# A change to a kernel

A Trainium2 kernel in raw Bass. Each change is traced through the code before it is run; then its result is given, and at the end why.

## The inputs

From the reference program:

~~~python
kernel_name = 'mk_seq_postln_d1_jaxref_r8_17b564'
~~~

The reference program's inputs, by name, type and shape:

~~~text
L0_attn_x: float32 [16, 512, 128]
L0_attn_Wz: float32 [128, 256]
L0_attn_Win: float32 [128, 648]
L0_attn_Wzg: float32 [256, 512]
L0_attn_Wout: float32 [512, 128]
L0_attn_dt_bias: float32 [8]
L0_attn_A_log: float32 [8]
L0_attn_D_param: float32 [8]
L0_ffn_P_w: float32 [64, 128]
L0_ffn_U1: float32 [12, 64]
L0_ffn_U2: float32 [12, 64]
L0_ffn_U3: float32 [12, 64]
L0_ffn_W1: float32 [12, 512, 128]
L0_ffn_W2: float32 [12, 128, 512]
L0_ffn_b2: float32 [12, 128]
~~~

## The kernel

This version passes the check below. Parts that the changes do not touch are left out, as marked.

~~~python
from contextlib import ExitStack
import numpy as np
import concourse.bass as bass
from concourse import mybir
F32 = mybir.dt.float32
F32R = mybir.dt.float32r
I32 = mybir.dt.int32
U32 = mybir.dt.uint32
ALU = mybir.AluOpType
ACT = mybir.ActivationFunctionType
AX = mybir.AxisListType
P = 128
D = 128
NB, T = 16, 512
NC = T // P
H, HD, NS = 8, 64, 64
NQ = H // 2
DI = H * HD
DZ = 2 * D
NK = DZ // P
E, TOPK = 12, 3
HID = 512
NH = HID // P
NG = E * D // T
EG = E // NG
NR = 3
# ... lines 27 to 29 left out
LOG_EXP = "natural_log_exp_and_others"
# ... lines 31 to 53 left out
class Batch:
    def __init__(self, reg, off):
        self.reg, self.off = reg, off
    def prev(self):
        return Batch(self.reg, self.off - 1)
    def index(self):
        if self.reg is None:
            return self.off
        return self.reg + self.off if self.off else self.reg
class Product:
    def __init__(self, sem, name, n, step=1, start=0, less=0):
        self.sem, self.name, self.n, self.step, self.start, self.less = sem, name, n, step, start, less
        self.done = 0
def layer_program(nc, x, Wz, Win, Wzg, Wout, dt_bias, A_log, D_param, P_w, U1T, U2T, U3T, W1T, W2T, b2, out):
    ctx = ExitStack()
    with ctx:
        def sb(name, shape, dt=F32):
            return ctx.enter_context(nc.sbuf_tensor(name, shape, dt))
# ... lines 72 to 79 left out
        wx_hi, wx_lo = sb("wx_hi", [P, DI], F32R), sb("wx_lo", [P, DI], F32R)
# ... lines 81 to 83 left out
        ident = sb("ident", [P, P])
        ident_c = ident[:, :].unsqueeze(1).to_broadcast([P, NC, P])
        strict_r = sb("strict_r", [P, P], F32R)
        x_in = sb("x_in", [P, NC, D])
        xT = sb("xT", [P, T])
        halves_at = nc.sbuf_base
        xT_hi, xT_lo = sb("xT_hi", [P, T], F32R), sb("xT_lo", [P, T], F32R)
        S_wide = nc.alloc_sbuf_tensor_at("S_wide", [P, 2, 2, NQ * HD], F32, offset=halves_at)
        BT, CT = sb("BT", [P, T]), sb("CT", [P, T])
        B_tok = sb("B_tok", [P, NC, NS])
        Xd = sb("Xd", [P, NC, DI])
# ... lines 95 to 100 left out
        pw, ut = S[0:P_w.shape[0], 0, 0:D], S[0:P_w.shape[0], 0, D:2 * D]
# ... lines 102 to 105 left out
        dt_s = sb("dt_s", [P, 6, NC * H])
        silu = Wt[:, 0, :].rearrange("p (k t) -> p k t", k=NK)
        strict = zg[:, 0, 0:P]
# ... lines 109 to 133 left out
        delta, a_rows = sb("delta", [P, NC, H]), sb("a_rows", [P, H, NC])
        a = a_rows[:, :, :].rearrange("p h c -> p c h")
        a_parts, a_sums = sb("a_parts", [P, 2, NC, H], F32R), sb("a_sums", [P, 2, NC, H])
        a_hi, a_lo = a_parts[:, 0], a_parts[:, 1]
        ends = sb("ends", [P, (NC - 1) * H])
        total = sb("total", [P, NC * NQ])
        wbdt = sb("wbdt", [P, NS + H])
        eps = sb("eps", [P, 1])
        one, one_r = sb("one", [P, 1]), sb("one_r", [P, 1], F32R)
        router = sb("router", [P, NR * E])
        iota_i, iota_e = sb("iota_i", [P, E], I32), sb("iota_e", [P, E])
        bias_b, neg_a, d_b = sb("bias_b", [P, H]), sb("neg_a", [P, H]), sb("d_b", [P, H])
        xb = [ctx.enter_context(nc.psum_tensor(f"mix_bank{n}", [P, T], F32)) for n in range(NX)]
        hb = [ctx.enter_context(nc.psum_tensor(f"exp_bank{n}", [P, T], F32)) for n in range(NH)]
        rb = ctx.enter_context(nc.psum_tensor("turn_bank", [P, T], F32))
        unit = ctx.enter_context(nc.psum_tensor("unit_bank", [P, T], F32))
        prods = {}
# ... lines 151 to 157 stand in the diff
            ps_yw=NQ, ps_ys=NQ, gated=NQ, ps_out=1, v=1,
            ln1_v=6, ln1_s=2, x1=1, ps_x1T=1, x1T=1, ps_lg=1, lg=1, rt_v=8, rt_s=1, dw=1, ps_dwT=1, dwT=1, dw3T=1, dw3=2,
            ps_h=E - 1, ps_h_full=NH, gelu=NH,
            gelu_hi=NH, gelu_lo=NH // 2, gelu_lo_v=NH // 2, ps_b2=1, acc=1,
# ... lines 162 to 167 stand in the diff
        product("xw", E, less=2)
        product("xw_hi", E + 1, less=1)
        product("xw_lo", E + 1, less=1)
        for part, steps in (("endA", 6), ("endC", 5), ("endB", 5)):
            product(part + "_v", steps, 1, NB - 1)
            product(part + "_s", 2, 1, NB - 1)
            product(part + "_o", 1, 1, NB - 1)
            product(part + "_stored", 1, 16, NB - 1)
        product("x_in", 1, 16)
        product("stored", 1, 16)
        product("dw_out", 1, 16)
        product("rates_out", 2, 16)
        for n in range(2):
            product(f"row_in{n}", E // 2, 16, less=2 - n)
            product(f"seg_in{n}", H // 2, 16, 1)
            product(f"ctd_in{n}", NQ, 16)
# ... lines 184 to 190 stand in the diff
            v = (b.off - p.start) * p.n * p.step + ((p.n if k is None else k) - p.less) * p.step
            seen = waited.setdefault(id(eng), {})
            if (b.reg is None and v <= 0) or seen.get(name, -10**9) >= v:
                return
            seen[name] = v
            eng.wait_ge(p.sem, v if b.reg is None else b.reg * (p.n * p.step) + v)
            if eng is SP:
                alone(SP)
        def alone(eng):
            eng.nop(nofuse=True)
        def sig(name, ins):
            p = prods[name]
            p.done += 1
            ins.then_inc(p.sem, p.step)
        def link(eng, name, b, ins, count):
# ... lines 206 to 208 left out
        def mm3(ps, pairs, start=True, stop=True, before=lambda j: None, onto=False):
# ... lines 210 to 220 left out
        def mix_bank(b, use):
            if (b.off, use) in START_BANK:
                if (b.off, use) in START_FREE:
                    name, off, k = START_FREE[b.off, use]
                    wait(nc.tensor, name, Batch(None, off), k)
                return bank_of(use, b)
            n, before = mix_number(b.off, use), None
            for i in range(max(b.off - 1, 0), b.off + 1):
                for u in MIX_USES if i else MIX_FIRST:
                    if (i, u[0]) == (b.off, use):
                        break
                    if mix_number(i, u[0]) == n and (i, u[0]) not in START_BANK and not (i < 2 and u[0] == "dwT"):
                        before = u, Batch(None, i)
# ... lines 234 to 241 left out
        def first(b):
            return b.reg is None and b.off == 0
        def bank_of(use, b):
            if (b.off, use) in START_BANK:
                return (hb + [rb] + xb)[START_BANK[b.off, use]]
# ... lines 247 to 253 stand in the diff
        def round_rest(n, src, hi, lo):
            DVE.tensor_copy(hi, src).then_inc(sems["chain"], 1)
            DVE.wait_ge(sems["chain"], n)
            DVE.tensor_tensor(lo, src, hi.bitcast(F32), ALU.subtract).then_inc(sems["cast"], 1)
        def setup(eng):
            if eng is SP:
                SP.dma_start(x_in[:, :, :], x[0].rearrange("(c p) d -> p c d", p=P)).then_inc(prods["x_in"].sem, 16)
                SP.dma_start(st_win, Win[:, :]).then_inc(sems["win"], 16)
                SP.dma_start(st_wz, Wz[:, :]).then_inc(sems["wz"], 16)
                SP.dma_start(bias_b[:, :], dt_bias.partition_broadcast(P)).then_inc(sems["decay_par"], 16)
                SP.dma_start(neg_a[:, :], A_log.partition_broadcast(P)).then_inc(sems["decay_par"], 16)
                SP.dma_start(d_b[:, :], D_param.partition_broadcast(P)).then_inc(sems["decay_par"], 16)
                SP.dma_start(st_wzg, Wzg.rearrange("(k p) n -> p k n", p=P)).then_inc(sems["wzg"], 16)
                SP.wait_ge(sems["pad"], 5)
                SP.dma_start(dA_dram.rearrange("h (c t) -> (h c) t", t=P), cum_t[0:H * NC, :]).then_inc(sems["zero"], 16)
                SP.dma_start(pw, P_w[:, :]).then_inc(sems["small"], 16)
                for r, u in enumerate((U1T, U2T, U3T)):
                    SP.dma_start(ut[:, r * E:(r + 1) * E], u[:, :]).then_inc(sems["small"], 16)
                load_w(SP, range(RING))
                SP.dma_start(acc[:, :, :], x_rows(Batch(None, 1))).then_inc(sems["x_first"], 16)
            if eng is PO:
                PO.memset(ident[:, :], 0.0).then_inc(sems["ident"], 1)
                PO.wait_ge(sems["ident"], 1)
                PO.affine_select(out=ident[:, :], in_=ident[:, :], compare_op=ALU.not_equal, fill=1.0, base=0,
                                 pattern=[[-1, P]], channel_multiplier=1).then_inc(sems["ident"], 1)
                PO.memset(eps[:, :], LN_EPS).then_inc(sems["eps"], 1)
                PO.memset(wbdt[:, :], 0.0).then_inc(sems["pad"], 1)
                PO.memset(ut, 0.0).then_inc(sems["pad"], 1)
                PO.memset(rows[:, :], 0.0).then_inc(sems["pad"], 1)
                PO.memset(BT[:, :], 0.0).then_inc(sems["pad"], 1)
                PO.memset(cum_t[:, :], 0.0).then_inc(sems["pad"], 1)
                for m in (one[:, :], strict):
                    PO.memset(m, 1.0).then_inc(sems["masks"], 1)
                PO.memset(dwpad[:, :, :].bitcast(F32), 0.0).then_inc(sems["masks"], 1)
                PO.iota(iota_i[:, :], pattern=[[1, E]], base=0, channel_multiplier=0).then_inc(sems["masks"], 1)
                PO.wait_ge(sems["masks"], 4)
# ... lines 290 to 295 stand in the diff
                DVE.tensor_copy(wbdt[:, 0:NS], st_win[:, 0:NS]).then_inc(sems["wbdt"], 1)
                DVE.tensor_copy(wbdt[:, NS:NS + H], st_win[:, 2 * NS:2 * NS + H]).then_inc(sems["wbdt"], 1)
            if eng is PE:
                PE.wait_ge(sems["ident"], 2)
            if eng is AC:
                AC.preload_act_table_set(LOG_EXP)
                AC.wait_ge(sems["pad"], 5)
        def setup_z(eng):
# ... lines 304 to 322 stand in the diff
                AC.activation(wzg_hi[:, :, :], st_wzg, ACT.Copy, scale=0.5).then_inc(sems["wzg_hi"], 1)
            if eng is DVE:
# ... lines 325 to 331 stand in the diff
        late_slot = (0, 1, 0, 1, 0, 4, 1, 0, 4, 1, 2, 3)
        late_stage = [acc[:, :, :].rearrange("p c d -> p (c d)"), x_in[:, :, :].rearrange("p c d -> p (c d)"),
                      seg_b[0][:, :], seg_b[1][:, :], x1T]
        def w_tile(k):
# ... lines 336 to 340 left out
        def w_stage(k):
            if k < N1:
                return fbuf[:, k % RING, :], sems[f"ring{k % RING}"], 16 * (k // RING + 1)
# ... lines 344 to 354 left out
        def load_w(eng, ks):
            for k in ks:
                at, landed, n = w_stage(k)
                if eng is SP:
                    old = w_before(k)
                    if old >= 0:
                        if old >= NHP:
                            SP.wait_ge(sems["w_hi"], old - NHP + 1)
                        SP.wait_ge(sems["w_lo1" if on_dve(old) else "w_lo0"], rests(old))
                        SP.wait_ge(landed, n - 16)
                    SP.dma_start(at, w_tile(k)[0]).then_inc(landed, 16)
        def split_w(eng, ks):
            for k in ks:
                _, hi, lo = w_tile(k)
                at, landed, n = w_stage(k)
                if k < NHP:
                    if eng is DVE:
                        DVE.wait_ge(landed, n)
                        DVE.tensor_copy(hi, at).then_inc(sems["w_hi_v"], 1)
                        DVE.wait_ge(sems["w_hi_v"], k + 1)
                elif eng is AC:
                    AC.wait_ge(landed, n)
                    AC.copy(hi, at).then_inc(sems["w_hi"], 1)
                if eng is (DVE if on_dve(k) else PO):
                    if k >= NHP:
                        eng.wait_ge(sems["w_hi"], k - NHP + 1)
                    eng.tensor_tensor(lo, at, hi.bitcast(F32), ALU.subtract).then_inc(sems["w_lo1" if on_dve(k) else "w_lo0"], 1)
        def load_b2(eng):
            if eng is PO:
                wait(PO, "state", Batch(None, 0))
# ... lines 385 to 391 left out
        def split_b2():
# ... lines 393 to 395 left out
            for n in range(2):
                ins = DVE.tensor_copy(both(slice(0, P))[:, n], St[:, :])
            ins.then_inc(sems["b2_cut"], 1)
            DVE.wait_ge(sems["b2_cut"], 1)
            DVE.tensor_tensor(St[lo, :], St[lo, :], both(lo)[:, 0].bitcast(F32), ALU.subtract).then_inc(sems["b2_cut"], 1)
            DVE.wait_ge(sems["b2_cut"], 2)
            for n in range(2):
                ins = DVE.tensor_copy(both(lo)[:, n], St[lo, :])
            ins.then_inc(sems["b2_cut"], 1)
        def first_weights_ready(eng, k=N1 - 1):
# ... lines 406 to 409 left out
        def second_weights_ready(eng):
            if eng in (PE, AC, DVE):
                eng.wait_ge(sems["w_lo0"], rests(LAST_P))
                eng.wait_ge(sems["w_lo1"], rests(NW - 1))
# ... lines 414 to 422 stand in the diff
        def router_product(eng):
# ... lines 424 to 434 stand in the diff
                    PE.wait_ge(sems["x_first"], 16)
                else:
                    wait(PE, "x_in", b)
                xs = acc if early else x_in
                ps = mix_bank(b, "xT")
                for c in range(NC):
                    last = PE.transpose(ps[:, tok(c)], xs[:, c, :], ident[:, :])
                sig("ps_xT", last)
            if eng is AC:
                wait(AC, "ps_xT", b)
# ... lines 445 to 447 left out
                if 0 in parts:
                    AC.copy(xT_hi[:, :], bank_of("xT", b)[:, :])
                if 1 in parts:
                    sig("xT", AC.copy(xT[:, :], bank_of("xT", b)[:, :]))
            if eng is DVE:
                wait(DVE, "xT", b)
                wait(DVE, "ps_X" if early else "ps_yw", b.prev())
                full = bank_of("xT", b)[:, :] if early else xT[:, :]
                sig("xT_lo", DVE.tensor_tensor(xT_lo[:, :], full, xT_hi[:, :].bitcast(F32), ALU.subtract))
        def mix_dt(eng, b):
            if eng is PE:
                wait(PE, "xT", b)
                ps = mix_bank(b, "dtB")
                for c in range(NC):
                    last = PE.matmul(ps[:, c * P:c * P + NS + H], xT[:, tok(c)], wbdt[:, :], start=True, stop=True)
                sig("ps_dtB", last)
            ps = bank_of("dtB", b)[:, :].rearrange("p (c n) -> p c n", c=NC)
            e, u, den, one, m, q = (dt_s[:, n, :] for n in range(6))
            flat = delta[:, :, :].rearrange("p c h -> p (c h)")
# ... lines 467 to 475 stand in the diff
            if eng is AC:
                if table:
                    AC.preload_act_table_set(LOG_EXP)
                wait(AC, "dt_v", b, 4)
                sig("dt_s", AC.activation(e, e, ACT.Exp))
                wait(AC, "dt_v", b, 5)
                sig("dt_s", AC.activation(m, u, ACT.Ln))
            if eng is DVE and on is PO:
                wait(DVE, "dt_v", b, 8)
                sig("dt_q", DVE.reciprocal(q, den))
            if eng is on:
                n = [0 if 0 in parts else 4]
                def step(ins):
                    link(on, "dt_v", b, ins, n)
                    alone(on)
            if eng is on and 0 in parts:
                wait(on, "dt_raw", b)
                step(on.tensor_tensor(delta[:, :, :], delta[:, :, :], bias_b[:, :].unsqueeze(1).to_broadcast([P, NC, H]),
                                      ALU.add))
                step(on.tensor_scalar(e, flat, 0.0, None, ALU.min))
                step(on.tensor_scalar(flat, flat, 0.0, None, ALU.max))
                step(on.tensor_tensor(e, e, flat, ALU.subtract))
            if eng is on and 1 in parts:
                wait(on, "dt_s", b, 1)
                alone(on)
                step(on.tensor_scalar(u, e, 1.0, None, ALU.add))
                step(on.tensor_scalar(den, u, -1.0, None, ALU.add))
                step(on.tensor_scalar(one, den, 0.0, None, ALU.is_equal))
                step(on.tensor_tensor(den, den, one, ALU.add))
                if on is DVE:
                    sig("dt_q", DVE.reciprocal(q, den))
                wait(on, "dt_q", b)
                step(on.tensor_tensor(q, q, e, ALU.mult))
                wait(on, "dt_s", b, 2)
                step(on.tensor_tensor(q, q, m, ALU.mult))
                step(on.tensor_tensor(one, one, e, ALU.mult))
                step(on.tensor_tensor(q, q, one, ALU.add))
                step(on.tensor_tensor(flat, flat, q, ALU.add))
                wait(on, "ps_ends", b.prev())
                wait(on, "ps_dA", b.prev())
# ... lines 516 to 521 stand in the diff
                ps = mix_bank(b, "BC")
                sig("ps_BC", mm3(ps[:, :], [(wbc_hi[:, :], wbc_lo[:, :], xT_hi[:, :], xT_lo[:, :])]))
            if eng is AC:
                wait(AC, "ps_BC", b)
                wait(AC, "ps_G", b.prev())
                wait(AC, "ctd", b.prev())
                AC.copy(BT[0:NS, :], bank_of("BC", b)[0:NS, :])
                AC.copy(CT[0:NS, :], bank_of("BC", b)[NS:2 * NS, :])
                sig("BC", AC.copy(CT[NS:2 * NS, :], bank_of("BC", b)[NS:2 * NS, :]))
        def mix_load_next(eng, b):
            if eng is SP:
                wait(SP, "ps_xT", b)
                wait(SP, "x1", b)
                sig("x_in", SP.dma_start(x_in[:, :, :], x_rows(Batch(b.reg, b.off + 1))))
# ... lines 536 to 541 left out
        def mix_z(eng, b, ks=range(NK)):
            for k in ks:
                if eng is PE:
                    wait(PE, "xT_lo", b)
# ... lines 546 to 556 left out
        def mix_silu_split(eng, b, on=PO, ks=range(NK)):
            for k in ks:
                if eng is AC:
                    wait(AC, "silu", b, k + 1)
                    wait(AC, "ps_y", b.prev().prev())
                    sig("silu_hi", AC.copy(sp_hi[:, k, :], silu[:, k, :]))
                if eng is on:
                    wait(on, "silu_hi", b, k + 1)
                    sig("silu_lo", on.tensor_tensor(sp_lo[:, k, :], silu[:, k, :], sp_hi[:, k, :].bitcast(F32),
                                                    ALU.subtract))
        def mix_X(eng, b, cs, on=DVE):
            for c in cs:
                if eng is PE:
                    ps = mix_bank(b, f"X{c}")
                    sig("ps_X", mm3(ps[:, :], [(xT_hi[:, tok(c)], xT_lo[:, tok(c)], wx_hi[:, :], wx_lo[:, :])]))
                if eng is on:
                    wait(on, "ps_X", b, c + 1)
                    wait(on, "ps_yw", b.prev())
                    sig("Xd", (AC.copy if on is AC else DVE.tensor_copy)(Xd[:, c, :], bank_of(f"X{c}", b)[:, :]))
        def mix_zg(eng, b, ns=range(NQ)):
            for q in ns:
                if eng is PE:
                    ps = mix_bank(b, f"zg{q}")
                    w = slice(q * P, (q + 1) * P)
                    sig("ps_zg", mm3(ps[:, :], [(wzg_hi[:, k, w], wzg_lo[:, k, w], sp_hi[:, k, :], sp_lo[:, k, :])
                                                for k in range(NK)], before=lambda k: wait(PE, "silu_lo", b, k + 1)))
                if eng is AC:
                    wait(AC, "ps_zg", b, q + 1)
                    wait(AC, "ps_out", b.prev())
                    sig("zg", AC.copy(zg[:, q, :], bank_of(f"zg{q}", b)[:, :]))
        R1 = slice(0, H * NC)
        def mix_rates(eng, b, start=True, row_first=False):
            if eng is PE:
                wait(PE, "a_split", b)
                ps = mix_bank(b, "rates")
                sig("ps_dA", PE.transpose(ps[R1, 0:P], a_rows[:, :, :].rearrange("p h c -> p (h c)"), ident[:, :]))
            if eng is AC:
                wait(AC, "ps_ends", b)
                wait(AC, "ecum", b.prev())
                wait(AC, "rates_out", b.prev())
                sig("dA", AC.activation(dA_t[R1, :], bank_of("rates", b)[R1, 0:P], ACT.Exp))
            if eng is DVE:
                wait(DVE, "dA", b)
                wait(DVE, "ends", b.prev())
                parts = bank_of("rates", b)[:, P:2 * P].rearrange("p (k x n) -> p k n x", k=2, x=2)
                sig("end_sum", DVE.tensor_reduce(a_sums[:, :, :, :].rearrange("p k c h -> p k (c h)"), parts, AX.X, ALU.add))
                wait(DVE, "rates_out", b.prev())
                sig("ecum", DVE.tensor_tensor_scan(cum_t[R1, :], dA_t[R1, :], one[R1, :].to_broadcast([H * NC, P]),
                                                   1.0, ALU.mult, ALU.mult))
            if eng is SP:
                rates_out(b, 0)
                rates_out(b, 1)
                if row_first:
                    expert_row(SP, b.prev(), 1)
                rates_back(b)
                if start:
                    start_rows(eng, b)
# ... lines 614 to 640 left out
        def mix_scores(eng, b):
            if eng is PE:
                wait(PE, "BC", b)
                ps = mix_bank(b, "G")
                for c in range(NC):
                    last = PE.matmul(ps[:, tok(c)], BT[:, tok(c)], CT[:, tok(c)], start=True, stop=True)
                sig("ps_G", last)
            if eng is AC:
                wait(AC, "ps_G", b)
                wait(AC, "G_dt", b.prev())
                sig("Gm", AC.copy(Gm[:, :, :].rearrange("p c t -> p (c t)"), bank_of("G", b)[:, :]))
        def mix_ends(eng, b):
            if eng is PE:
                wait(PE, "a_split", b)
# ... lines 655 to 668 left out
            if eng is PO:
                wait(PO, "ends", b)
                flat = delta[:, 0:NC - 1, :].rearrange("p c h -> p (c h)")
# ... lines 672 to 675 left out
                for c in range(NC - 1):
                    wait(PO, "Xd", b, c + 1)
# ... lines 678 to 736 left out
        def mix_score_step(eng, b, h):
            G = Gh[h % 2]
# ... lines 739 to 747 left out
        def mix_score_skip(eng, b, h):
            G = Gh[h % 2]
            if eng is DVE:
                wait(DVE, "G_dt", b, h + 1)
                flat = G[:, :, :].rearrange("p c t -> p (c t)")
                sig("G_skip", DVE.scalar_tensor_tensor(flat, unit[:, :], d_b[:, h:h + 1], flat, ALU.mult, ALU.add))
        def mix_decay(eng, b, h):
# ... lines 755 to 768 left out
            if eng is PO:
                wait(PO, "scan", b, h + 1)
                wait(PO, "G_dt" if first(b) else "G_skip", b, h + 1)
                sig("W", PO.tensor_tensor(W, W, Gh[h % 2][:, :, :].rearrange("p c t -> p (c t)"), ALU.mult))
        def mix_from_start(eng, b, q):
            if eng is DVE:
                wait(DVE, f"ctd_in{q % 2}", b, 2 * (q // 2 + 1))
                wait(DVE, "BC", b)
                if first(b):
                    DVE.wait_ge(sems["C_bank"], 1)
                sig("ctd", DVE.tensor_tensor(ctd[:, q % 2, :], ctd[:, q % 2, :], (rb if first(b) else CT)[:, P:T], ALU.mult))
        def skip_tables(eng):
            if eng is PO:
                PO.wait_ge(sems["decay_par"], 48)
                for n in range(2):
                    PO.tensor_tensor(row_b[n][:, :].rearrange("p (h t) -> p h t", h=NC),
                                     ident_c,
                                     d_b[:, n * NC:(n + 1) * NC].unsqueeze(2).to_broadcast([P, NC, P]),
                                     ALU.mult).then_inc(sems["diag"], 1)
        def mix_y_skip(eng, b, q):
            if eng is PE:
                ps = mix_bank(b, f"y{q}")
                PE.wait_ge(sems["diag"], 2)
                wait(PE, "Xd", b)
# ... lines 793 to 824 left out
        def mix_y_pair(eng, b, q, parts=(0, 1)):
# ... lines 826 to 840 left out
        def mix_out(eng, b):
            if eng is PE and first(b):
                ps = mix_bank(b, "out")
                wait(PE, "ctd", b)
                for bank, cs in ((ps, (0, 1)), (rb, (2, 3))):
# ... lines 846 to 850 left out
                    if bank is ps:
                        last.then_inc(sems["out_half"], 1)
# ... lines 853 to 861 left out
            if eng is DVE and first(b):
                DVE.wait_ge(sems["out_half"], 1)
                wait(DVE, "x_in", b)
                for k, (bank, cs) in enumerate(((bank_of("out", b), slice(0, 2)), (rb, slice(2, 4)))):
                    if k:
                        wait(DVE, "ps_out", b)
                    add = DVE.tensor_tensor(x_in[:, cs, :], bank[:, :].rearrange("p (c d) -> p c d", c=NC)[:, cs, :], x_in[:, cs, :], ALU.add)
# ... lines 869 to 876 stand in the diff
                wait(DVE, "ps_out", b)
                wait(DVE, "x_in", b)
                sig("v", DVE.tensor_tensor(x_in[:, :, :], bank_of("out", b)[:, :].rearrange("p (c d) -> p c d", c=NC),
                                           x_in[:, :, :], ALU.add))
        def norm_stats(eng, b, pre, src, cs=range(NC), left=None):
            half_var = nrm[:, 0, cs[0]:cs[-1] + 1]
            if eng is DVE:
                n = [0]
                for c in cs if left is None else left:
                    last = DVE.bn_stats(st6[:, c, :], src[:, c, :])
                link(DVE, pre + "_v", b, last, n)
                alone(DVE)
# ... lines 889 to 892 left out
        def norm_root(eng, b, pre, cs=range(NC)):
            lnv, r0 = (nrm[:, k, cs[0]:cs[-1] + 1] for k in range(1, 3))
            if eng is AC:
                if first(b):
                    AC.wait_ge(sems["eps"], 1)
# ... lines 898 to 901 left out
        def norm_apply(eng, b, pre, src, dst, done, before_write, cs=range(NC)):
# ... lines 903 to 922 left out
        def route_stats(eng, b, table=True):
# ... lines 924 to 942 left out
        def route_logits(eng, b, on=AC):
# ... lines 944 to 1003 left out
        def spread_weight(eng, b, e):
            if eng is PE:
                PE.wait_ge(sems["dw0"], 1)
                if e < 2:
                    wait(PE, "zg", Batch(None, 1), 3 - e)
# ... lines 1009 to 1013 left out
            if eng is AC:
                AC.wait_ge(sems["spread"], 3)
                AC.copy(wide[0], spread_bank[e][:, :]).then_inc(sems["weight0"], 1)
        def weigh_hidden(b, hcs):
            DVE.wait_ge(sems["weight0"], 1)
            wait(DVE, "ps_h", b, 1)
            for hc in hcs:
                DVE.tensor_tensor(hb[hc][:, :], hb[hc][:, :], wide[0], ALU.mult).then_inc(sems["scaled"], 1)
        def weigh_input(b, e):
# ... lines 1023 to 1026 left out
            ins = DVE.tensor_tensor(wide[e % 2], spread_bank[e][:, :], x1T, ALU.mult)
            if e == 1:
                ins.then_inc(sems["xw1"], 1)
            else:
                sig("xw", ins)
        def first_split(eng, b, e):
            at, src = (e + 2) % NH, wide[1] if e else rb[:, :]
# ... lines 1034 to 1088 left out
        def expert_split(eng, b, e, parts=(0, 1)):
# ... lines 1090 to 1092 left out
            for k, (n, cols) in enumerate(pieces):
                if k not in parts:
                    continue
                if eng is AC:
# ... lines 1097 to 1103 left out
                    elif e >= 2 and (b.reg is not None or b.off < NB - 1):
                        wait(AC, "ps_zg", Batch(b.reg, b.off + 1))
# ... lines 1106 to 1111 left out
        def expert_in(eng, b, e):
            if eng is PE:
                hi, lo = in_halves(b, e)
                wait(PE, "xw_lo", b, e + 2)
                for hc in hidden(b) if e == E - 1 else range(NH):
# ... lines 1117 to 1119 left out
                    if first(b) and e == 0:
                        wait(PE, *(("Xd", Batch(None, 1), 3), ("Xd", Batch(None, 1), 3), ("Xd", Batch(None, 1), 4), ("lg", b))[hc])
# ... lines 1122 to 1134 left out
        def expert_gelu(eng, b, part=range(NH), rest=True):
# ... lines 1136 to 1157 left out
        def last_gelu(eng, b):
            order = hidden(b)
            for i, k in enumerate(order):
                g, hi, lo = zg[:, k, :], sp_hi[:, k, :], sp_lo[:, k, :]
                if eng is AC:
# ... lines 1163 to 1165 left out
                    if i == NH - 1:
                        wait(AC, "gelu", b)
                        AC.copy(hi, g).then_inc(sems["end_hi_s"], 1)
                if eng is DVE:
                    if i < NH - 1:
                        wait(DVE, "ps_h", b, E - 2 if i < 2 else E - 1)
                        wait(DVE, "gelu", b, i + 1)
                        DVE.tensor_copy(hi, g).then_inc(sems["end_hi"], 1)
                        DVE.wait_ge(sems["end_hi"], i + 1)
                    else:
                        wait(DVE, "ps_h_full", b)
                        DVE.wait_ge(sems["end_hi_s"], 1)
                    DVE.tensor_tensor(lo, g, hi.bitcast(F32), ALU.subtract).then_inc(sems["end_lo"], 1)
        def first_last_out(b):
# ... lines 1180 to 1182 left out
            def high(i):
                k = order[i]
                if i < NH - 1:
                    PE.wait_ge(sems["end_hi"], i + 1)
                else:
                    PE.wait_ge(sems["end_hi_s"], 1)
                PE.matmul(ps, sp_hi[:, k, tok(0)], w2_hi[:, k, cols], start=i == 0, stop=False)
                PE.matmul(ps, sp_hi[:, k, tok(0)], w2_lo[:, k, cols], start=False, stop=False)
            def low(i):
                k = order[i]
                PE.wait_ge(sems["end_lo"], i + 1)
# ... lines 1194 to 1202 left out
        def last_out(eng, b):
# ... lines 1204 to 1206 left out
            if eng is PE:
                wait(PE, "comb", b, (m - NH) // NG * (E + 1) + ((m - NH) % NG + 1) * EG)
                wait(PE, "acc", b)
                for half in range(2):
# ... lines 1211 to 1214 left out
                    if half == 0:
                        last.then_inc(sems["half"], 1)
                    else:
                        sig("ps_y", last)
            if eng is DVE:
                DVE.wait_ge(sems["half"], 1)
# ... lines 1221 to 1249 left out
        def expert_out(eng, b, c, gs=range(NG)):
# ... lines 1251 to 1306 left out
        def body(eng, b, front_next, norm_before=True):
# ... lines 1308 to 1328 left out
            if not norm_before and eng is PE:
                wait(PE, "dw3T", p)
                wait(PE, "Xd", b, 4)
            if not norm_before and eng is AC:
                wait(AC, "xw", p, 3)
                AC.copy(unit[:, :].rearrange("p (c t) -> p c t", c=NC), ident_c).then_inc(sems["unit"], 1)
            if not norm_before:
                split_w(eng, [N1 + 3])
            if not norm_before and eng is DVE:
                DVE.wait_ge(sems["unit"], 1)
# ... lines 1339 to 1401 left out
            if not norm_before:
                for n in range(2):
                    if eng is SP:
                        wait(SP, "scan", b, H - 1 + n)
# ... lines 1406 to 1462 left out
            if front_next:
                mix_X(eng, nxt, [0, 1])
            expert_out(eng, p, 3, range(NG - 1, NG))
        def keep_busy(bank, n):
            for _ in range(n):
                PE.matmul(bank[:, 0:P], ident[:, :], ident[:, :], start=True, stop=True)
        def start_pe(b, nxt):
            keep_busy(rb, 4)
            mix_x(PE, b)
            keep_busy(rb, 6)
            PE.wait_ge(sems["wbdt"], 2)
# ... lines 1474 to 1497 stand in the diff
            mix_y_carried(b, 0, False)
            mix_y_skip(PE, b, 1)
            mix_dt(PE, nxt)
            mix_y_within(b, 1, True)
# ... lines 1502 to 1516 left out
            mix_rates(PE, nxt)
            mix_ends(PE, nxt)
            route_transpose(PE, b)
            mix_X(PE, nxt, [2])
            route_logits(PE, b)
            mix_X(PE, nxt, [3])
            expert_in(PE, b, 0)
            mix_zg(PE, nxt, range(3))
# ... lines 1525 to 1527 left out
            mix_zg(PE, nxt, [3])
            route_rows(PE, b)
            first_weights_ready(PE)
        def start_dve(b, nxt):
# ... lines 1532 to 1557 stand in the diff
            split_w(DVE, range(8, 10))
            mix_y(DVE, b, NQ - 1)
            split_b2()
            mix_step(DVE, nxt)
            mix_out(DVE, b)
# ... lines 1563 to 1567 left out
            mix_rates(DVE, nxt)
            first_split(DVE, b, 0)
            first_weights_ready(DVE)
            route_logits(DVE, b, on=DVE)
            route_weights(DVE, b)
            weigh_input(b, 1)
            first_split(DVE, b, 1)
# ... lines 1575 to 1597 stand in the diff
            mix_zg(AC, b, [2])
            mix_score_step(AC, b, 3)
            split_w(AC, [6])
            mix_zg(AC, b, [3])
            mix_score_step(AC, b, 4)
            mix_score_step(AC, b, 5)
            split_w(AC, [7])
            mix_score_step(AC, b, 6)
            split_w(AC, [8])
            mix_score_step(AC, b, 7)
            mix_dt(AC, nxt)
            split_w(AC, [9])
            mix_bc(AC, nxt)
            mix_step(AC, nxt, table=False)
# ... lines 1612 to 1624 left out
            mix_X(AC, nxt, [3], on=AC)
            mix_silu_split(AC, nxt, ks=range(1, NK))
            split_w(AC, [N1])
            mix_ends(AC, nxt)
            mix_scores(AC, nxt)
            first_weights_ready(AC)
            split_w(AC, [N1 + 1])
            mix_score_step(AC, nxt, 0)
            mix_zg(AC, nxt, range(1))
            route_weights(AC, b)
            mix_zg(AC, nxt, range(1, 3))
            first_split(AC, b, 1)
            spread_weight(AC, b, 0)
            route_rows(AC, b)
            split_w(AC, [N1 + 2])
# ... lines 1640 to 1647 stand in the diff
                mix_decay(PO, b, 2 * q)
                mix_decay(PO, b, 2 * q + 1)
                if q == 0:
                    split_w(PO, range(4, 6))
                    load_b2(PO)
                if 0 < q < NQ - 1:
                    split_w(PO, [5 + q])
            mix_step(PO, nxt)
            wait(PO, "x1", b)
            split_w(PO, range(10, 12))
            mix_silu_split(PO, nxt)
            split_w(PO, [N1])
            wait(PO, "dwr", b)
# ... lines 1661 to 1674 stand in the diff
            load_w(SP, [9])
            mix_y(SP, b, 1)
            load_b2(SP)
            load_w(SP, range(10, 12))
            wait(SP, "ps_xT", nxt)
            load_w(SP, [N1])
            wait(SP, "x1", b)
            load_w(SP, [N1 + 1])
# ... lines 1683 to 1686 left out
            load_w(SP, range(N1 + 2, N1 + 4))
# ... lines 1688 to 1729 left out
        def program(eng):
# ... lines 1731 to 1748 left out
            if eng is SP:
                wait(SP, "endA_stored", Batch(None, NB - 1))
                wait(SP, "endC_stored", Batch(None, NB - 1))
                wait(SP, "endB_stored", Batch(None, NB - 1))
# ... lines 1753 to 1793 left out
~~~

## The check

Each version is built for the chip and then run in the instruction-level simulator with its race detector on. The run must end, and the outputs must be finite and agree with the reference within bounds. A version can fail by a data race, a semaphore race, a deadlock, NaN or inf, wrong values, a read of memory that it has not written, or a refusal by the build. The simulator fills memory that was never written with NaN and refuses most reads of bytes that still belong to an earlier tile.

## Change 1, to the kernel above

~~~diff
--- before.py
+++ after.py
@@ -151,7 +151,7 @@
         def product(name, n, step=1, start=0, less=0):
             prods[name] = Product(ctx.enter_context(nc.semaphore(name)), name, n, step, start, less)
         for name, n in dict(
-            ps_xT=1, xT=1, xT_lo=1, ps_dtB=1, dt_raw=1, dt_v=15, dt_s=2, dt_q=1, a_split=1, ps_BC=1, BC=1,
+            ps_xT=1, xT=1, xT_lo=1, ps_dtB=1, dt_raw=1, dt_s=2, dt_q=1, a_split=1, ps_BC=1, BC=1,
             ps_z=NK, tanh=NK, silu=NK, silu_hi=NK, silu_lo=NK, ps_X=NC, Xd=NC, ps_zg=NQ, zg=NQ,
             ps_dA=1, dA=1, ecum=1, ps_G=1, Gm=1, ps_ends=1, end_sum=1, ends=1, end_dt=1, Xde=NC - 1,
             ps_st=2, state=NC - 2, st_tmp=NC - 2, ctd=NQ, scan=H, G_dt=H, W=H,
@@ -162,6 +162,7 @@
             ps_y=NC * NG, comb=NC * (E + 1), ln2_v=6, ln2_s=2, o=1,
         ).items():
             product(name, n)
+        product("dt_v", 15, 1, 1)
         product("G_skip", H, 1, 1)
         product("S_zero", 1, 1, 1)
         product("S_full", 1, 1, 1)
@@ -184,7 +185,7 @@
         sems = {n: ctx.enter_context(nc.semaphore("set_" + n)) for n in
                 ("win", "wz", "wzg", "wbdt", "small", "decay_par", "ring0", "ring1", "ring2", "ring3",
                  "late0", "late1", "late2", "late3", "late4", "diag", "seg0", "seg1", "seg2", "seg3", "seg4", "seg5", "seg6", "seg7", "b2_zero", "b2_in", "b2_cut", "wout", "x_first", "dw0", "spread", "weight0", "scaled", "xw1", "unit", "wzg_hi", "w_hi", "w_hi_v", "w_lo0", "w_lo1",
-                 "ident", "C_bank", "out_half", "v_half", "eps", "end_hi", "end_hi_s", "end_lo", "half", "masks", "cast", "chain", "alog", "neg_a", "ps_r", "router", "pad", "zero")}
+                 "ident", "C_bank", "out_half", "eps", "end_hi", "end_hi_s", "end_lo", "half", "masks", "cast", "chain", "act_par", "neg_a", "ps_r", "router", "pad", "zero")}
         waited = {}
         def wait(eng, name, b, k=None):
             p = prods[name]
@@ -247,7 +248,7 @@
             return xb[mix_number(b.off, use)]
         tok = lambda c: slice(c * P, (c + 1) * P)
         PE, DVE, AC, PO, SP = nc.tensor, nc.vector, nc.scalar, nc.gpsimd, nc.sync
-        NCAST = 7
+        NCAST, NSTEP = 7, 13
         mix_stage = Xd[:, :, :].rearrange("p c n -> p (c n)")
         st_win, st_wz = mix_stage[:, 0:648], mix_stage[:, 648:904]
         st_wzg = Wt[:, 1, :].rearrange("p (k n) -> p k n", k=NK)
@@ -290,6 +291,10 @@
                 PO.affine_select(out=strict, in_=strict, compare_op=ALU.is_gt, fill=0.0, base=0,
                                  pattern=[[-1, P]], channel_multiplier=1).then_inc(sems["masks"], 1)
             if eng is DVE:
+                DVE.wait_ge(sems["masks"], 5)
+                DVE.tensor_copy(strict_r[:, :], strict)
+                DVE.tensor_copy(one_r[:, :], one[:, :]).then_inc(sems["cast"], 1)
+                DVE.tensor_copy(iota_e[:, :], iota_i[:, :]).then_inc(sems["cast"], 1)
                 DVE.wait_ge(sems["win"], 16)
                 DVE.wait_ge(sems["pad"], 1)
                 round_rest(1, st_win[:, 0:2 * NS], wbc_hi[:, :], wbc_lo[:, :])
@@ -304,19 +309,21 @@
             if eng is DVE:
                 DVE.wait_ge(sems["wz"], 16)
                 round_rest(2, st_wz, wz_hi[:, :], wz_lo[:, :])
-                round_rest(3, st_win[:, 2 * NS + H:], wx_hi[:, :], wx_lo[:, :])
-            if eng is PE:
-                PE.wait_ge(sems["cast"], 1)
+            if eng is PE:
+                PE.wait_ge(sems["cast"], 3)
                 PE.wait_ge(sems["wbdt"], 2)
-        def setup_masks(eng):
-            if eng is DVE:
-                DVE.wait_ge(sems["masks"], 5)
-                DVE.wait_ge(sems["ident"], 2)
-                DVE.tensor_copy(strict_r[:, :], strict)
-                DVE.tensor_copy(one_r[:, :], one[:, :]).then_inc(sems["cast"], 1)
-                DVE.tensor_copy(iota_e[:, :], iota_i[:, :]).then_inc(sems["cast"], 1)
-                DVE.tensor_copy(unit[:, :].rearrange("p (c t) -> p c t", c=NC), ident_c).then_inc(sems["cast"], 1)
-                DVE.wait_ge(sems["decay_par"], 48)
+        def setup_unit():
+            DVE.wait_ge(sems["ident"], 2)
+            DVE.tensor_copy(unit[:, :].rearrange("p (c t) -> p c t", c=NC), ident_c).then_inc(sems["cast"], 1)
+            DVE.wait_ge(sems["cast"], NCAST)
+        def setup_x(eng):
+            src = st_win[:, 2 * NS + H:]
+            if eng is AC:
+                AC.wait_ge(sems["win"], 16)
+                AC.copy(wx_hi[:, :], src).then_inc(sems["act_par"], 1)
+            if eng is DVE:
+                DVE.wait_ge(sems["act_par"], 1)
+                DVE.tensor_tensor(wx_lo[:, :], src, wx_hi[:, :].bitcast(F32), ALU.subtract).then_inc(sems["cast"], 1)
         def setup_zg(eng):
             if eng is AC:
                 AC.wait_ge(sems["wzg"], 16)
@@ -325,7 +332,6 @@
                 DVE.wait_ge(sems["wzg_hi"], 1)
                 DVE.scalar_tensor_tensor(wzg_lo[:, :, :], st_wzg, 0.5, wzg_hi[:, :, :].bitcast(F32),
                                          ALU.mult, ALU.subtract).then_inc(sems["cast"], 1)
-                DVE.wait_ge(sems["cast"], NCAST)
         NW, RING = 2 * E, 4
         N1, NHP, LO_V, LO_E, E3 = 12, 2, (0, 1, 2, 3, 8, 9, 19, 20, 21, 22, 23), (2, 3), 4
         LAST_P = max(k for k in range(NW) if k not in LO_V)
@@ -414,9 +420,9 @@
         def neg_a_ready(eng):
             if eng is AC:
                 AC.wait_ge(sems["decay_par"], 48)
-                AC.activation(neg_a[:, :], neg_a[:, :], ACT.Exp).then_inc(sems["alog"], 1)
-            if eng is DVE:
-                DVE.wait_ge(sems["alog"], 1)
+                AC.activation(neg_a[:, :], neg_a[:, :], ACT.Exp).then_inc(sems["act_par"], 1)
+            if eng is DVE:
+                DVE.wait_ge(sems["act_par"], 2)
                 DVE.tensor_scalar(neg_a[:, :], neg_a[:, :], -1.0, None, ALU.mult).then_inc(sems["neg_a"], 1)
             if eng in (PO, DVE):
                 eng.wait_ge(sems["neg_a"], 1)
@@ -424,11 +430,11 @@
             if eng is PE:
                 PE.wait_ge(sems["small"], 16 * 4)
                 PE.wait_ge(sems["pad"], 5)
-                wait(PE, "Xd", Batch(None, 0), 1)
-                PE.matmul(hb[0][:, 0:NR * E], pw, ut[:, 0:NR * E], start=True, stop=True).then_inc(sems["ps_r"], 1)
+                wait(PE, "Xd", Batch(None, 0), 4)
+                PE.matmul(hb[3][:, 0:NR * E], pw, ut[:, 0:NR * E], start=True, stop=True).then_inc(sems["ps_r"], 1)
             if eng is DVE:
                 DVE.wait_ge(sems["ps_r"], 1)
-                DVE.tensor_copy(router[:, :], hb[0][:, 0:NR * E]).then_inc(sems["router"], 1)
+                DVE.tensor_copy(router[:, :], hb[3][:, 0:NR * E]).then_inc(sems["router"], 1)
         def mix_x(eng, b, early=False, parts=(0, 1)):
             if eng is PE:
                 if early:
@@ -467,9 +473,13 @@
             if eng is AC:
                 wait(AC, "ps_dtB", b)
                 wait(AC, "ps_st", b.prev())
-                AC.copy(B_tok[:, :, :], ps[:, :, 0:NS])
+                if not first(b):
+                    AC.copy(B_tok[:, :, :], ps[:, :, 0:NS])
                 wait(AC, "G_dt", b.prev())
-                sig("dt_raw", AC.copy(delta[:, :, :], ps[:, :, NS:NS + H]))
+                raw = AC.copy(delta[:, :, :], ps[:, :, NS:NS + H])
+                sig("dt_raw", raw)
+                if first(b):
+                    AC.copy(B_tok[:, :, :], ps[:, :, 0:NS])
         def mix_step(eng, b, on=PO, table=True, parts=(0, 1)):
             e, u, den, one, m, q = (dt_s[:, n, :] for n in range(6))
             flat = delta[:, :, :].rearrange("p c h -> p (c h)")
@@ -516,6 +526,45 @@
                 step(on.tensor_tensor(a, delta[:, :, :], neg_a[:, :].unsqueeze(1).to_broadcast([P, NC, H]), ALU.mult))
                 step(on.tensor_copy(a_hi, a))
                 sig("a_split", on.tensor_tensor(a_lo, a, a_hi.bitcast(F32), ALU.subtract))
+        def first_step(eng, b):
+            e, u, den, qe, m, q = (dt_s[:, n, :] for n in range(6))
+            flat = delta[:, :, :].rearrange("p c h -> p (c h)")
+            if eng is AC:
+                AC.wait_ge(sems["chain"], 4)
+                sig("dt_s", AC.activation(e, e, ACT.Exp))
+                setup_zg(AC)
+                AC.wait_ge(sems["chain"], 5)
+                sig("dt_s", AC.activation(m, u, ACT.Ln))
+            if eng is DVE:
+                n = [2]
+                def step(ins):
+                    n[0] += 1
+                    ins.then_inc(sems["chain"], 1)
+                    DVE.wait_ge(sems["chain"], n[0])
+                    alone(DVE)
+                DVE.wait_ge(sems["decay_par"], 48)
+                wait(DVE, "dt_raw", b)
+                step(DVE.tensor_tensor(delta[:, :, :], delta[:, :, :], bias_b[:, :].unsqueeze(1).to_broadcast([P, NC, H]),
+                                       ALU.add))
+                step(DVE.scalar_tensor_tensor(e, flat, -1.0, flat, ALU.mult, ALU.min))
+                setup_x(DVE)
+                wait(DVE, "dt_s", b, 1)
+                alone(DVE)
+                step(DVE.tensor_scalar(u, e, 1.0, None, ALU.add))
+                step(DVE.scalar_tensor_tensor(den, u, 1.0, u, ALU.is_equal, ALU.add))
+                step(DVE.tensor_scalar(den, den, -1.0, None, ALU.add))
+                sig("dt_q", DVE.reciprocal(q, den))
+                step(DVE.tensor_scalar(flat, flat, 0.0, None, ALU.max))
+                step(DVE.scalar_tensor_tensor(qe, u, 1.0, e, ALU.is_equal, ALU.mult))
+                step(DVE.tensor_tensor(flat, flat, qe, ALU.add))
+                wait(DVE, "dt_q", b)
+                step(DVE.tensor_tensor(q, q, e, ALU.mult))
+                wait(DVE, "dt_s", b, 2)
+                step(DVE.tensor_tensor(q, q, m, ALU.mult))
+                step(DVE.tensor_tensor(flat, flat, q, ALU.add))
+                step(DVE.tensor_tensor(a, delta[:, :, :], neg_a[:, :].unsqueeze(1).to_broadcast([P, NC, H]), ALU.mult))
+                step(DVE.tensor_copy(a_hi, a))
+                sig("a_split", DVE.tensor_tensor(a_lo, a, a_hi.bitcast(F32), ALU.subtract))
         def mix_bc(eng, b):
             if eng is PE:
                 wait(PE, "xT_lo", b)
@@ -869,8 +918,8 @@
                     if k:
                         sig("v", add)
                     else:
-                        add.then_inc(sems["v_half"], 1)
-                        DVE.wait_ge(sems["v_half"], 1)
+                        add.then_inc(sems["chain"], 1)
+                        DVE.wait_ge(sems["chain"], NSTEP + 3)
                         for c in range(2):
                             DVE.bn_stats(st6[:, c, :], x_in[:, c, :])
             elif eng is DVE:
@@ -1474,24 +1523,22 @@
             mix_dt(PE, b)
             setup_z(PE)
             mix_bc(PE, b)
-            PE.wait_ge(sems["cast"], 3)
+            PE.wait_ge(sems["cast"], 4)
             mix_z(PE, b)
+            PE.wait_ge(sems["cast"], 5)
             mix_X(PE, b, range(2))
-            keep_busy(rb, 11)
-            mix_X(PE, b, range(2, 4))
-            keep_busy(rb, 3)
-            PE.wait_ge(sems["masks"], 5)
-            PE.wait_ge(sems["cast"], 4)
             mix_rates(PE, b)
             mix_ends(PE, b)
+            mix_X(PE, b, range(2, 4))
+            keep_busy(rb, 8)
+            PE.wait_ge(sems["cast"], 6)
+            mix_zg(PE, b, range(1))
+            mix_scores(PE, b)
             router_product(PE)
-            keep_busy(rb, 8)
-            mix_scores(PE, b)
-            PE.wait_ge(sems["router"], 1)
-            PE.wait_ge(sems["cast"], NCAST)
-            mix_zg(PE, b, range(2))
+            mix_zg(PE, b, range(1, 2))
             mix_states(PE, b)
             mix_x(PE, nxt, True)
+            PE.wait_ge(sems["router"], 1)
             mix_zg(PE, b, range(2, NQ))
             mix_y_skip(PE, b, 0)
             mix_y_within(b, 0, True)
@@ -1532,26 +1579,26 @@
             mix_x(DVE, b)
             setup_z(DVE)
             neg_a_ready(DVE)
-            setup_masks(DVE)
-            split_w(DVE, range(0, 2))
-            mix_step(DVE, b)
+            first_step(DVE, b)
             mix_z(DVE, b)
-            mix_X(DVE, b, range(2))
-            mix_silu_split(DVE, b, on=DVE)
             DVE.wait_ge(sems["zero"], 16)
             mix_rates(DVE, b)
             setup_zg(DVE)
+            mix_silu_split(DVE, b, on=DVE)
+            wait(DVE, "Xd", b, 2)
             mix_X(DVE, b, range(2, 4))
+            setup_unit()
             router_product(DVE)
-            split_w(DVE, range(2, 4))
             mix_decay(DVE, b, 0)
             mix_decay(DVE, b, 1)
+            split_w(DVE, range(0, 2))
             mix_states(DVE, b)
             mix_from_start(DVE, b, 0)
             for q in range(1, NQ):
                 mix_decay(DVE, b, 2 * q)
                 mix_decay(DVE, b, 2 * q + 1)
                 if q == 1:
+                    split_w(DVE, range(2, 4))
                     mix_x(DVE, nxt, True)
                 mix_from_start(DVE, b, q)
                 mix_y(DVE, b, q - 1)
@@ -1575,23 +1622,23 @@
             weigh_hidden(b, range(NH))
         def start_act(b, nxt):
             mix_x(AC, b)
+            setup_x(AC)
             neg_a_ready(AC)
             mix_dt(AC, b)
-            setup_zg(AC)
-            mix_step(AC, b, table=False)
+            first_step(AC, b)
             mix_z(AC, b)
+            mix_rates(AC, b)
             mix_silu_split(AC, b, on=DVE)
-            AC.preload_act_table_set(LOG_EXP)
-            mix_rates(AC, b)
             mix_ends(AC, b)
+            mix_X(AC, b, range(2), on=AC)
             mix_bc(AC, b)
-            split_w(AC, range(2, 4))
             mix_scores(AC, b)
             mix_score_step(AC, b, 0)
             mix_score_step(AC, b, 1)
             AC.copy(rb[:, :], CT[:, :]).then_inc(sems["C_bank"], 1)
             mix_zg(AC, b, range(1))
             mix_x(AC, nxt, True)
+            split_w(AC, range(2, 4))
             mix_zg(AC, b, [1])
             split_w(AC, range(4, 6))
             mix_score_step(AC, b, 2)
@@ -1640,8 +1687,7 @@
             mix_zg(AC, nxt, [3])
             mix_score_step(AC, nxt, 1)
         def start_pool(b, nxt):
-            neg_a_ready(PO)
-            mix_step(PO, b)
+            wait(PO, "a_split", b)
             skip_tables(PO)
             mix_ends(PO, b)
             for q in range(NQ):
@@ -1661,14 +1707,13 @@
             split_w(PO, range(N1 + 1, N1 + 3))
             mix_ends(PO, nxt)
         def start_sp(b, nxt):
-            load_w(SP, range(RING, RING + 2))
             SP.wait_ge(sems["zero"], 16)
             mix_rates(SP, b, start=False)
             seg_row(b, 2)
             start_rows(SP, b)
             for h in range(3, H):
                 seg_row(b, h)
-            load_w(SP, range(6, 8))
+            load_w(SP, range(RING, 8))
             SP.dma_start(wout[:, :, :], Wout.rearrange("(q p) n -> p q n", p=P)).then_inc(sems["wout"], 16)
             load_w(SP, [8])
             mix_y(SP, b, 0)
~~~

### Trace

**Step 1. The hunks in order.**
- `dt_v` becomes `product("dt_v", 15, 1, 1)`, so batch 0 has no counts.
- `v_half` goes, and `alog` becomes `act_par`.
- `NSTEP = 13` is added.
- DVE `setup` gains the `strict_r`, `one_r` and `iota_e` casts.
- `setup_z` loses its third `round_rest`, and PE waits `cast` 3 there.
- `setup_masks` goes, and `setup_unit` and `setup_x` are new. AC now writes `wx_hi` and DVE writes `wx_lo`.
- `setup_zg` loses the NCAST wait.
- `neg_a_ready` uses `act_par` 2.
- The router product moves from `hb[0]` after `Xd` 1 to `hb[3]` after `Xd` 4.
- `mix_dt` on batch 0 copies `delta` first and `B_tok` after the signal.
- `first_step` is new. It runs on DVE and AC over `dt_s`, `delta` and `a_parts`, counted on `chain`.
- `mix_out` takes `chain` NSTEP+3.
- The start programs of all five engines are reordered.

**Step 2. The `cast` count.** All increments are on DVE. `one_r` gives 1, `iota_e` 2, `wbc_lo` 3, `wz_lo` 4, `wx_lo` (in `setup_x`) 5, `wzg_lo` 6 and `unit` 7. PE waits 3 before `mix_bc`, 4 before `mix_z`, 5 before `mix_X` and 6 before `mix_zg`. Each number names its producer, and `NCAST = 7` is reached by the `unit` copy just before its wait. `strict_r` has no increment, but it precedes `one_r` on DVE, a strict FIFO queue by the Trainium skill's TensorE page, and the old code relied on the same pair. PE no longer waits on `masks`. `DVE.wait_ge(sems["masks"], 5)` precedes the casts, and PE has waited for `ident` 2 itself.

**Step 3. The `chain` count.** `round_rest(1)` and `round_rest(2)` give 1 and 2. In `first_step`, n starts at 2:
- bias add 3, `e` 4, `u` 5, `den` 6 and 7
- max 8, `qe` 9, `flat` 10
- `q*e` 11, `q*m` 12, `flat` 13
- `a` 14, `a_hi` 15

That is thirteen steps. `mix_out` adds 16, which equals NSTEP+3. AC waits 4 for `e` and 5 for `u`, which match. Only DVE increments, so no other sum can satisfy a wait.

**Step 4. The arithmetic.** `e` = min(-x, x) = -|x|, then exp, then `u = e+1`. `den = (u==1)+u-1` gives 1 where u is 1 and u-1 elsewhere. `qe = (u==1)*e`. The result is max(x,0) + qe + e·ln(u)/den. Where u is 1, ln is 0 and only e remains, so there is no division by zero. `flat` is overwritten by the max only after `e` was formed and waited for. AC's Ln reads `u`, which is not written again in this step. `reciprocal` into `q` is waited for by `dt_q`. Values agree with the old form.

**Step 5. `act_par`.** AC runs `setup_x` (1) and then `neg_a_ready` (2). DVE waits 2 first and 1 later. Both increments come from AC in order, and in `setup_x` and `neg_a_ready` AC waits only for DMAs. No cycle and no semaphore race.

**Step 6. Is anything on `dt_v` for batch 0 still needed?** For b=0, v = -15+k, which is at most 0, so such waits return. Readers of `delta` need another order. PO has `wait(PO, "a_split", b)`. AC's `mix_rates` waits `ps_ends`, which PE signals after waiting `a_split`, and this precedes every score step. PO's later `mix_step(nxt)` reads `neg_a` and reuses `dt_s`. `a_split` follows DVE's `neg_a` wait and its `dt_s` 2 wait. `bias_b` is covered by `decay_par` 48 in `skip_tables`.

**Step 7. Staging memory.** `st_win` and `st_wz` lie in `Xd` columns 0 to 903, chunks 0 and 1. AC writes those after `ps_X`, which PE issues after `cast` 5, so every DVE read of them is complete. AC's own read for `wx_hi` is complete too, since DVE waits `act_par` 1 before the `wx_lo` that gives `cast` 5. `st_wzg` in `Wt[:,1]` is read by `setup_zg` before `mix_decay(2)`. `silu` in `Wt[:,0]` is read by the silu split before `mix_decay(0)`.

**Step 8. `Xd` has two producers.** AC signals chunks 0 and 1, DVE chunks 2 and 3. `wait(DVE, "Xd", b, 2)` orders the groups, so the counts mean what readers take them for.

**Step 9. `B_tok` after `dt_raw`.** Its reader in `mix_states` on PE comes after `mix_scores`, whose `wait(PE, "BC", b)` names a later AC instruction, so the data is there. The second question is the dtB bank. A reuse gated only by `dt_raw` could overlap the `B_tok` read. `mix_rates` is safe: `a_split` follows `dt_s` 1, which AC issues after `B_tok`. For `z` and `X0`/`X1` the answer sits in START_BANK and START_FREE, which are left out. This stays open.

**Step 10. Bank order.** PE now issues zg0 before G. The router uses `hb[3]` after all of `Xd`, and `router` is waited for before zg2. zg1, the states and the next xT run between. Whether any of them holds `hb[3]` is in the omitted table. The paired edits (`Xd` 4, both `hb[3]` lines, the moved wait) are mutually consistent. `keep_busy(rb, 8)` precedes G, and AC writes `rb` only after `ps_G`, so no overlap exists there.

**Step 11. Liveness up to the rates.** AC does `mix_z`, then rates (needs `ps_ends`), then silu_hi, ends, X0 and X1. PE does z, X0, X1, rates, ends. DVE does `mix_z`, rates (needs `dA`), `setup_zg`, silu_lo, then X2 after AC's X1. Printed waits run forward only. A START_FREE entry tying rates to `Xd` would close a cycle, but it is not visible.

**Step 12. Weight loads.** SP now issues load 4 after `seg_row` 7. AC's `split_w(4..5)` stands before score step 2, and PO's stands before W2. If `seg_row` 7 waited for a scan that itself needs W3, the chain of that scan, W3, PO's split and load 4 would close on itself. The sems `seg0` to `seg7` are one per row, which suggests separate landing places. `seg_row`'s body is left out, so no wait on a scan is shown. Loads 4 to 7 also need DVE splits 0 to 3. Splits 0 and 1 come after decay 1, and 2 and 3 after decay 3, with AC's `split_w(2..3)` before its wait for load 4. These printed waits run forward.

**Step 13. Activation tables.** The `LOG_EXP` preload after `mix_z` is gone. The Trainium skill's ScalarE page says a back-end pass places a load before each activation that needs one, so this costs time, not values.

**Step 14. Weighing.** Every printed count and producer closes. The riskiest new access is AC's write of `Xd[:,0:2]` over the weight stage, closed by `PE.wait_ge(sems["cast"], 5)`. Residual risk lies first in a cycle through the late `load_w`, then in a bank conflict on dtB or `hb[3]`. The forecast is a pass.

Verdict before the run: it passes the check (chance of passing: 66 in 100).

### Result

The version passed the check.

## Why change 1 passed

A near version failed with a semaphore race:

~~~text
SemaphoreRace: Pool (I-18955) waits for semaphore $116 Xd >= 1, which can be met by Activation (I-16199) (incremented it to 1) and also by DVE (I-10149) (incremented it to 3): on hardware the wait may pass after either.
~~~

From that version to this one:

~~~diff
--- before.py
+++ after.py
@@ -431,9 +431,9 @@
                 PE.wait_ge(sems["small"], 16 * 4)
                 PE.wait_ge(sems["pad"], 5)
-                wait(PE, "Xd", Batch(None, 0), 1)
-                PE.matmul(hb[0][:, 0:NR * E], pw, ut[:, 0:NR * E], start=True, stop=True).then_inc(sems["ps_r"], 1)
+                wait(PE, "Xd", Batch(None, 0), 4)
+                PE.matmul(hb[3][:, 0:NR * E], pw, ut[:, 0:NR * E], start=True, stop=True).then_inc(sems["ps_r"], 1)
             if eng is DVE:
                 DVE.wait_ge(sems["ps_r"], 1)
-                DVE.tensor_copy(router[:, :], hb[0][:, 0:NR * E]).then_inc(sems["router"], 1)
+                DVE.tensor_copy(router[:, :], hb[3][:, 0:NR * E]).then_inc(sems["router"], 1)
         def mix_x(eng, b, early=False, parts=(0, 1)):
             if eng is PE:
@@ -1536,8 +1536,8 @@
             mix_scores(PE, b)
             router_product(PE)
-            PE.wait_ge(sems["router"], 1)
             mix_zg(PE, b, range(1, 2))
             mix_states(PE, b)
             mix_x(PE, nxt, True)
+            PE.wait_ge(sems["router"], 1)
             mix_zg(PE, b, range(2, NQ))
             mix_y_skip(PE, b, 0)
@@ -1586,4 +1586,5 @@
             setup_zg(DVE)
             mix_silu_split(DVE, b, on=DVE)
+            wait(DVE, "Xd", b, 2)
             mix_X(DVE, b, range(2, 4))
             setup_unit()
~~~

The change gives the counter `Xd` of the first batch two incrementing engines. AC copies chunks 0 and 1 through `mix_X(AC, b, range(2), on=AC)`, and DVE copies chunks 2 and 3 through `mix_X(DVE, b, range(2, 4))`. The code's rule is that the value k means chunks 0 to k-1 are written. The DVE copy itself waits for `ps_X` and for the previous batch's `ps_yw`, neither of which says that AC has finished. `wait(DVE, "Xd", b, 2)` makes DVE wait for both AC increments, so 1 and 2 are AC's and 3 and 4 are DVE's.

Of the lines that order these two engines, the near version lacks only that one. Its message names Pool waiting for `Xd >= 1`, met by Activation ("incremented it to 1") or by DVE ("incremented it to 3"). The wait is likely the first trip of `wait(PO, "Xd", b, c + 1)` in `mix_ends`. Had DVE come first, Pool could have read chunk 0 before AC wrote it. The kernel before the change was protected because this batch's four copies all ran on DVE, by the default `on=DVE`. The near version's other differences, in the router bank and its waits, do not order these two engines. The deciding rule comes from the message, that one wait must not be satisfiable by either of two unordered engines' increments; the chunk meaning comes from the code.

The trace in hindsight. The forecast was right. Step 8 decided it: it names both producers of `Xd` and the wait that orders them, which is what the near version lacks. The closing step named a different access as riskiest, the write over the weight stage, closed by `PE.wait_ge(sems["cast"], 5)`; that closure also holds. Recounts agree: `cast` reaches 7, `chain` 15 after thirteen steps and 16 in `mix_out`, `masks` 5. Steps 9, 10, 11 and 12 left doubts on left-out lines: the dtB bank, `hb[3]`, a START_FREE cycle and the late `load_w`. The pass settles these for the simulator only; nothing was run on a chip. Step 7's claim about `Wt` also rested on the left-out body of `mix_decay`.

To carry over. When part of a counted series of writes moves to another engine, check that each of the second engine's increments is ordered after the first engine's increments, as a wait for the first engine's full count does, or after the waits that count only the first engine's, since a wait on its input product need not give either order.
